# A change to a kernel

A Trainium2 kernel in Tile for eight cores. Each change is traced through the code before it is run; then its result is given, and at the end why.

## The inputs

From the reference program:

~~~python
kernel_name = 'mk_conv_preact_d2_conv_nchw256_cc35da'
~~~

The reference program's inputs, by name, type and shape, before any split over the cores:

~~~text
x: bfloat16 [8, 256, 64, 64]
L0_conv_w_qkv: bfloat16 [768, 256, 1, 1]
L0_conv_w_dw: bfloat16 [768, 1, 5, 5]
L0_conv_w_pw: bfloat16 [768, 8, 1, 1]
L0_conv_w_proj: bfloat16 [256, 512, 1, 1]
L1_conv_qkv_w: bfloat16 [768, 256]
L1_conv_out_w: bfloat16 [256, 256]
L1_conv_proj_lw: bfloat16 [64, 64]
L1_conv_proj_lb: bfloat16 [64]
~~~

## The kernel

This version passes the check below. Parts that the changes do not touch are left out, as marked.

~~~python
import concourse.bass as bass
import concourse.tile as tile
from concourse import mybir
from concourse.masks import make_identity
BF = mybir.dt.bfloat16
F32 = mybir.dt.float32
U32 = mybir.dt.uint32
AF = mybir.ActivationFunctionType
ALU = mybir.AluOpType
AX = mybir.AxisListType
PSUM = bass.MemoryType.PSUM
DRAM = bass.MemoryType.DRAM
class Evac:
# ... lines 14 to 24 left out
    def add(self, eng, ns):
        self.load[eng] += ns
# ... lines 27 to 51 left out
def gn_finish(nc, pool, pspool, mv, gmat, tag):
# ... lines 53 to 55 left out
    nc.vector.tensor_tensor(s[:, :, 1], s[:, :, 1], mv[:, :, 1], op=ALU.add)
    gp = pspool.tile([128, 512], F32, name=tag + "gp", tag="mm")
# ... lines 58 to 63 left out
    nc.vector.tensor_tensor(var[:], g[:, :, 0], g[:, :, 0], op=ALU.mult)
    nc.vector.tensor_tensor(var[:], g[:, :, 1], var[:], op=ALU.subtract)
    nc.vector.tensor_scalar(var[:], var[:], 1e-5, None, op0=ALU.add)
    nc.scalar.activation(var[:], var[:], AF.Ln)
    nc.scalar.activation(sc[:], var[:], AF.Exp, scale=-0.5)
    nc.vector.tensor_tensor(bi[:], g[:, :, 0], sc[:], op=ALU.mult)
    nc.vector.tensor_scalar(bi[:], bi[:], -1.0, None, op0=ALU.mult)
    return sc, bi
def load_wT(nc, ev, pool, pspool, ident, src_rows, nrow_tiles, ncol_tiles, dst, tag):
    for t in range(nrow_tiles):
        w = pool.tile([128, ncol_tiles * 128], BF, name=tag + "w", tag="wload", bufs=3)
        for po, n, ap in src_rows(t):
            nc.sync.dma_start(out=w[po:po + n, :], in_=ap)
        pt = pspool.tile([128, 4, 128], BF, name=tag + "pt", tag="mm")
        for c in range(ncol_tiles):
            nc.tensor.transpose(pt[:, c, :], w[:, c * 128:(c + 1) * 128], ident[:])
# ... lines 80 to 84 left out
def stage_l0(tc, nc, ev, ins, cst, x, x1, gst):
    ident, identf, gmat = cst["ident"], cst["identf"], cst["gmat"]
    eps15 = cst["eps15"]
    mask8 = cst["mask8"]
    with (
        tc.tile_pool(name="l0w", bufs=1) as wp,
        tc.tile_pool(name="l0d", bufs=1, space=DRAM) as dp,
        tc.tile_pool(name="l0o", bufs=1) as op_,
    ):
        wqkvT = wp.tile([128, 2, 768], BF, name="wqkvT")
        wprojT = wp.tile([128, 4, 256], BF, name="wprojT")
        aggq = op_.tile([128, 8, 1024], BF, name="aggq")
        qr = op_.tile([128, 2, QP], BF, name="qr")
        a1 = op_.tile([128, 2, 256], BF, name="a1")
        irep8 = op_.tile([128, 128, 8], BF, name="irep8")
        nc.gpsimd.tensor_copy(irep8[:], ident[:].unsqueeze(2).to_broadcast([128, 128, 8]))
        with (
            tc.tile_pool(name="l0a", bufs=1) as ap_,
            tc.tile_pool(name="l0ps", bufs=6, space=PSUM) as ps,
            tc.tile_pool(name="l0kv", bufs=1, space=PSUM) as pkv,
        ):
            sc, bi = group_norm(nc, ev, ap_, ps, x, None, gmat, "g1")
            xn = ap_.tile([128, 2, 4096], BF, name="xn")
            for t in range(2):
                nc.vector.tensor_scalar(xn[:, t, :], x[:, t, :], sc[:, t:t + 1], bi[:, t:t + 1], op0=ALU.mult, op1=ALU.add)
# ... lines 110 to 115 left out
            for t in range(6):
                pt = ps.tile([128, 2, 128], BF, name="wpt", tag="mm")
                for c in range(2):
                    nc.tensor.transpose(pt[:, c, :], wraw[:, t, c * 128:(c + 1) * 128], ident[:])
                o = t * 128
                while o < (t + 1) * 128:
                    h, r = divmod(o, 24)
                    part, j = divmod(r, 8)
# ... lines 124 to 137 left out
            for t in range(2):
                pt = ps.tile([128, 4, 128], BF, name="wppt", tag="mm")
                for c in range(4):
                    nc.tensor.transpose(pt[:, c, :], wpraw[:, t, c * 128:(c + 1) * 128], ident[:])
# ... lines 142 to 151 left out
            for hh in range(2):
                nc.vector.tensor_scalar(pwx[:, :, hh, :], pwt[:], cst["parity"][:, hh:hh + 1], None, op0=ALU.mult)
# ... lines 154 to 156 left out
            nc.vector.tensor_copy(irep[:], ident[:].rearrange("p (s c) -> p s c", c=16).unsqueeze(2).to_broadcast([128, 8, 8, 16]))
            pwr = ap_.tile([128, 6, 8, 16], BF, name="pwr")
            nc.vector.tensor_copy(pwr[:], pwx[:].rearrange("p t a b -> p t (a b)").unsqueeze(2).to_broadcast([128, 6, 8, 16]))
            for t in range(6):
                pa = ps.tile([128, 512], F32, name="pa", tag="mm")
                for s in range(8):
                    nc.tensor.matmul(pa[:, s * 25:(s + 1) * 25], irep[:, s, :, :].rearrange("p j c -> p (j c)"), dwt[:, t, :], start=True, stop=True)
                for s in range(8):
                    nc.tensor.matmul(pa[:, 256 + s * 16:256 + (s + 1) * 16],
                                     pwr[:, t, :, :].rearrange("p j c -> p (j c)"),
                                     ident[:, s * 16:(s + 1) * 16], start=True, stop=True)
# ... lines 168 to 170 left out
            tmp = ap_.tile([128, 240, 4, 5], BF, name="dtmp", tag="win", bufs=2)
            dv = dwrep[:].rearrange("p s (y d) -> p (s y) d", d=5)
            nc.gpsimd.tensor_tensor(
                tmp[:],
                dv.unsqueeze(2).to_broadcast([128, 240, 4, 5]),
                cst["toep"][:].unsqueeze(1).to_broadcast([128, 240, 4, 5]), op=ALU.mult)
            with nc.allow_low_precision("one nonzero term per sum"):
                nc.vector.tensor_reduce(dall[:], tmp[:], axis=AX.X, op=ALU.add)
            dall_v = dall[:].rearrange("p (s y) w -> p s (y w)", y=5)
            qstore = dp.tile([6, 128, QP], BF, name="qstore")
# ... lines 181 to 187 left out
            akv = [ap_.tile([128, 8, 4, 257], BF, name=f"akv{i}", tag="akv", bufs=2) for i in range(2)]
# ... lines 189 to 197 left out
            def proj_tile(idx):
# ... lines 199 to 203 left out
                for ch in range(8):
                    pp = ps.tile([128, 512], F32, name="pp", tag="mm")
                    for c in range(2):
                        nc.tensor.matmul(pp[:], wqkvT[:, c, t * 128:(t + 1) * 128], xn[:, c, ch * 512:(ch + 1) * 512], start=(c == 0), stop=(c == 1))
                    ev.copy(v[:, :, 2 + ch * 8:10 + ch * 8, 0:16], pp[:].rearrange("p (h b f) -> p f h b", f=4, b=16))
                nc.sync.dma_start(out=qstore[t], in_=q)
                win = ap_.tile([128, 8, PH], BF, name="win", tag="win", bufs=2)
# ... lines 211 to 220 left out
                cw = ap_.tile([128, 8, 20, 16], BF, name="cw", tag="cw", bufs=2)
                nc.gpsimd.tensor_tensor(
                    cw[:],
                    dall_v[:, t * 8:(t + 1) * 8, :].unsqueeze(3).to_broadcast([128, 8, 20, 16]),
                    pwrep[:, t * 8:(t + 1) * 8, :].unsqueeze(2).to_broadcast([128, 8, 20, 16]), op=ALU.mult)
                cws[t] = cw
            def conv_kv(idx):
# ... lines 228 to 232 left out
                for m in range(8):
                    pc = ps.tile([128, 512], F32, name="pc", tag="mm")
# ... lines 235 to 247 left out
            def kv2_acc(half):
                b = akv[half]
                for m in range(8):
                    for w in range(4):
                        nc.tensor.matmul(kv2[:, half, :], b[:, m, w, 0:128], b[:, m, w, 128:257],
                                         start=(m == 0 and w == 0 and half == 0), stop=(m == 7 and w == 3), skip_group_check=True)
            def conv_q(t):
                win, cw = wins[t], cws[t]
                wv = win[:].rearrange("p s (h b) -> p s h b", b=PITCH)
                for pr in range(4):
                    for nh in range(2):
                        pc = ps.tile([128, 512], F32, name="pq", tag="mm")
# ... lines 260 to 269 left out
            def kv1_tiles(lo, hi):
                for t in range(lo, hi):
                    pk = ps.tile([128, 512], F32, name="pk", tag="mm")
# ... lines 273 to 277 left out
                    for hf in range(2):
                        nc.tensor.matmul(kv1[:, hf, :], b[:, hf * 128:(hf + 1) * 128], b[:, 256 + hf * 129:256 + (hf + 1) * 129],
                                         start=(t == 0 and hf == 0), stop=(t == 31), skip_group_check=True)
            def fold(kv, hf, woff, tag):
                m1 = ap_.tile([128, 128], BF, name=tag + "m", tag="m1", bufs=2)
                nc.vector.tensor_tensor(m1[:], kv[:, hf, 0:128], mask8[:], op=ALU.mult)
                pt = ps.tile([128, 128], BF, name=tag + "t", tag="mm")
                nc.tensor.transpose(pt[:], m1[:], ident[:])
                m1T = ap_.tile([128, 128], BF, name=tag + "mT", tag="m1T", bufs=2)
                nc.vector.tensor_copy(m1T[:], pt[:])
                pa = ps.tile([128, 256], F32, name=tag + "a", tag="mm")
                nc.tensor.matmul(pa[:], m1T[:], wprojT[:, woff + hf, :], start=True, stop=True)
                return pa
            def branch1():
                ksc = ap_.tile([128, 2, 32], BF, name="ksc")
                nc.gpsimd.memset(ksc[:], 0.0)
                for hf in range(2):
                    nc.vector.tensor_scalar(ksc[:, hf, hf * 16:(hf + 1) * 16], mask8[:, ::8], kv1[:, hf, 128:129], None, op0=ALU.mult)
# ... lines 296 to 300 left out
                for bk in range(2):
                    pd = ps.tile([128, 512], F32, name="pd1", tag="mm")
# ... lines 303 to 306 left out
                    ln = ap_.tile([128, 512], F32, name="ln1", tag="ln", bufs=1)
                    nc.scalar.activation(ln[:], pd[:], AF.Ln, bias=eps15[:])
                    nc.scalar.activation(rc[:, bk, :], ln[:], AF.Exp, scale=-1.0)
                for j in range(8):
                    for hf in range(2):
                        pr = ps.tile([128, 512], F32, name="pr1", tag="mm")
# ... lines 313 to 315 left out
                        nc.vector.tensor_tensor(q, q, pr[:], op=ALU.mult)
            def branch2_w():
# ... lines 318 to 323 left out
                for tt in range(4):
                    nc.gpsimd.tensor_copy(irep2[:, tt, :, :, :], ident[:, tt * 32:(tt + 1) * 32].rearrange("p (s o) -> p s o", s=2).unsqueeze(2).to_broadcast([128, 2, 4, 16]))
                a2r = ap_.tile([128, 8, 256], BF, name="a2r")
                pk = ps.tile([128, 8], F32, name="pk2", tag="mm")
                for t in range(0, 8, 2):
                    pa = ps.tile([128, 2, 256], F32, name="pa2", tag="mm")
# ... lines 330 to 338 left out
                for w in range(4):
                    nc.vector.tensor_scalar(a2z[:, w, :, :], a2r[:], cst["wmask"][:, w:w + 1], None, op0=ALU.mult)
                ksc2 = ap_.tile([128, 8, 32], BF, name="ksc2")
                nc.gpsimd.memset(ksc2[:], 0.0)
                for t in range(8):
                    nc.vector.tensor_scalar(ksc2[:, t, (t % 2) * 16:(t % 2 + 1) * 16], mask8[:, ::8], kr[:, t:t + 1], None, op0=ALU.mult)
                return ksc2
            def branch2_q(ksc2):
                rc = ap_.tile([128, 2, 512], BF, name="rc2")
                for nh in range(2):
                    pd = ps.tile([128, 512], F32, name="pd2", tag="mm")
# ... lines 350 to 352 left out
                    ln = ap_.tile([128, 512], F32, name="ln2", tag="ln", bufs=1)
                    nc.scalar.activation(ln[:], pd[:], AF.Ln, bias=eps15[:])
                    nc.scalar.activation(rc[:, nh, :], ln[:], AF.Exp, scale=-1.0)
                for nh in range(2):
                    for t in range(8):
                        pr = ps.tile([128, 512], F32, name="pr2", tag="mm")
                        nc.tensor.matmul(pr[:], irep8[:, t * 16:(t + 1) * 16, :].rearrange("p a b -> p (a b)"), rc[:, nh, :], start=True, stop=True)
                        q = aggq[:, t, nh * 512:(nh + 1) * 512]
                        nc.vector.tensor_tensor(q, q, pr[:], op=ALU.mult)
            def final():
                for nh in range(2):
                    for ph in range(4):
                        j = ph * 2 + nh
                        for mt in range(2):
                            pj = ps.tile([128, 512], F32, name="pj", tag="mm")
# ... lines 368 to 373 left out
                            nc.vector.tensor_tensor(x1v, pj[:].rearrange("p (h b) -> p h b", b=16), xv, op=ALU.add)
                            nc.vector.bn_stats(gst["st"][:, mt, j, :], x1v)
                            nc.vector.tensor_reduce(gst["xbp"][:, mt, ph, nh * 32:(nh + 1) * 32], x1v, axis=AX.X, op=ALU.add)
# ... lines 377 to 389 left out
            a2z = ap_.tile([128, 4, 8, 256], BF, name="a2z", tag="akv", bufs=2)
            q1s = ap_.tile([128, 2, 4096], BF, name="q1s", tag="akv", bufs=2)
# ... lines 392 to 398 left out
def make_consts(tc, nc, pool):
    c = {}
    ident = pool.tile([128, 128], BF, name="ident")
    make_identity(nc, ident[:])
    identf = pool.tile([128, 128], F32, name="identf")
    make_identity(nc, identf[:])
    c["ident"], c["identf"] = ident, identf
# ... lines 406 to 411 left out
    nc.gpsimd.affine_select(v, v, pattern=[[-8, 16], [0, 8]], compare_op=ALU.is_ge, fill=0.0, base=0, channel_multiplier=1)
    nc.gpsimd.affine_select(v, v, pattern=[[8, 16], [0, 8]], compare_op=ALU.is_ge, fill=0.0, base=7, channel_multiplier=-1)
    c["mask8"] = m8
    g = pool.tile([128, 128], F32, name="gmat")
    nc.vector.tensor_scalar(g[:], m8[:], 0.125, None, op0=ALU.mult)
    c["gmat"] = g
    par = pool.tile([128, 2], F32, name="parity")
    with nc.allow_low_precision("0/1 sums"):
        nc.vector.tensor_reduce(par[:], m8[:].rearrange("p (a q e) -> p q a e", q=2, e=8)[:, :, :, 0:1].rearrange("p q a e -> p q (a e)"), axis=AX.X, op=ALU.add)
    c["parity"] = par
    tp = pool.tile([128, 4, 5], BF, name="toep")
    nc.gpsimd.memset(tp[:], 1.0)
    nc.gpsimd.affine_select(tp[:], tp[:], pattern=[[-16, 4], [-16, 5]], compare_op=ALU.is_ge, fill=0.0, base=0, channel_multiplier=1)
    nc.gpsimd.affine_select(tp[:], tp[:], pattern=[[16, 4], [16, 5]], compare_op=ALU.is_ge, fill=0.0, base=15, channel_multiplier=-1)
    c["toep"] = tp
    wm = pool.tile([128, 4], F32, name="wmask")
# ... lines 428 to 433 stand in the diff
        ksg = op_.tile([128, 64, 2, 64], BF, name="ksg")
        vsg = op_.tile([128, 2, 64, 64], BF, name="vsg")
        qc = op_.tile([128, 2, 4096], BF, name="qc")
        cq = op_.tile([128, 2, 4096], BF, name="cq")
        kq = op_.tile([128, 2, 64, 65], BF, name="kq")
        oht = op_.tile([128, 2, 64, 6], BF, name="oht")
        comp = op_.tile([128, 2, 64], BF, name="comp")
        woT = op_.tile([128, 4, 256], BF, name="woT")
# ... lines 442 to 447 stand in the diff
            tc.tile_pool(name="l1d", bufs=1, space=DRAM) as dp,
            tc.tile_pool(name="l1ps", bufs=8, space=PSUM) as ps,
        ):
            mv2 = ap_.tile([128, 2, 2], F32, name="mv2")
            for t in range(2):
                nc.vector.bn_aggr(mv2[:, t, :], gst["st"][:, t, :, :].rearrange("p a b -> p (a b)"))
            sc, bi = gn_finish(nc, ap_, ps, mv2, gmat, "g2")
            xn = ap_.tile([128, 2, 4096], BF, name="xn2")
            for ch in range(8):
                for t in range(2):
                    o = slice(ch * 512, (ch + 1) * 512)
                    nc.vector.tensor_scalar(xn[:, t, o], x1[:, t, o], sc[:, t:t + 1], bi[:, t:t + 1], op0=ALU.mult, op1=ALU.add)
            kvbT = ap_.tile([128, 128, 65], BF, name="kvbT")
            xb = ap_.tile([128, 2, 64], F32, name="xb")
            nc.vector.tensor_reduce(xb[:], gst["xbp"][:].rearrange("p t f n -> p t n f"), axis=AX.X, op=ALU.add)
            nc.vector.tensor_scalar(xb[:], xb[:], 1.0 / 64.0, None, op0=ALU.mult)
            for t in range(2):
                nc.vector.tensor_scalar(xb[:, t, :], xb[:, t, :], sc[:, t:t + 1], bi[:, t:t + 1], op0=ALU.mult, op1=ALU.add)
            w2T = ap_.tile([128, 2, 768], BF, name="w2T")
            wraw = ap_.tile([128, 6, 256], BF, name="wraw2", tag="wraw")
            nc.sync.dma_start(out=wraw[:], in_=ins["L1_conv_qkv_w"][:, :].rearrange("(t q) c -> q t c", q=128))
            for t in range(6):
                pt = ps.tile([128, 2, 128], BF, name="wpt2", tag="mm")
                for c in range(2):
                    nc.tensor.transpose(pt[:, c, :], wraw[:, t, c * 128:(c + 1) * 128], ident[:])
# ... lines 473 to 480 left out
            for t in range(2):
                pt = ps.tile([128, 4, 128], BF, name="wopt", tag="mm")
                for h in range(4):
                    nc.tensor.transpose(pt[:, h, :], wod[:, t, h, :, :].rearrange("p a b -> p (a b)"), ident[:])
# ... lines 485 to 489 left out
            nc.sync.dma_start(out=lb[:], in_=ins["L1_conv_proj_lb"][:].unsqueeze(1))
            for h2 in range(2):
                pw = ps.tile([128, 512], F32, name="pw2", tag="mm")
                nc.tensor.matmul(pw[:], pl[:].rearrange("p a b -> p (a b)"), woT[0:64, h2 * 2:h2 * 2 + 2, :].rearrange("p a b -> p (a b)"), start=True, stop=True)
                nc.scalar.copy(w2lT[:, h2 * 2:h2 * 2 + 2, :], pw[:].rearrange("p (a b) -> p a b", a=2))
            pb = ps.tile([128, 512], F32, name="pb2", tag="mm")
# ... lines 496 to 499 left out
            def topk():
                pq = ps.tile([128, 4, 64], F32, name="pqb", tag="mm")
# ... lines 502 to 509 left out
                for h2 in range(2):
                    pss = ps.tile([128, 512], F32, name="pss", tag="mm")
                    for hp in range(2):
                        nc.tensor.matmul(pss[0:64, hp * 64:(hp + 1) * 64], qkb[h2 * 64:(h2 + 1) * 64, hp, :], qkb[h2 * 64:(h2 + 1) * 64, 2 + hp, :], start=True, stop=True)
# ... lines 514 to 523 left out
                nc.vector.tensor_copy(ixf[:], ix8[:])
                oh = ap_.tile([64, 2, 6, 2, 64], BF, name="oh")
                for j in range(4):
                    nc.vector.tensor_tensor(oh[:, j // 2, :, j % 2, :], iota64[0:64, :].unsqueeze(1).to_broadcast([64, 6, 64]),
                                            ixf[:, j, 0:6].unsqueeze(2).to_broadcast([64, 6, 64]), op=ALU.is_equal)
                yield
                pt = ps.tile([128, 2, 6, 64], BF, name="poh", tag="mm")
                for h2 in range(2):
                    for t in range(6):
                        nc.tensor.transpose(pt[:, h2, t, :], oh[:, h2, t, :, :].rearrange("p a b -> p (a b)"), ident[0:64, 0:64])
                for h2 in range(2):
                    nc.vector.tensor_copy(oht[:, h2, :, :], pt[:, h2, :, :].rearrange("p t n -> p n t"))
                yield
                cs = ap_.tile([128, 2, 64], F32, name="cs")
                nc.vector.tensor_reduce(cs[:], oht[:], axis=AX.X, op=ALU.add)
# ... lines 539 to 544 stand in the diff
                    cur = []
                    if tp < 16:
                        for i in range(2):
                            t = tp * 2 + i
                            xs = [xn[:, c, t * 128:(t + 1) * 128] for c in range(2)]
                            p1 = ps.tile([128, 8, 64], F32, name="p1", tag="mm")
                            for c in range(2):
                                nc.tensor.matmul(p1[:].rearrange("p a b -> p (a b)"), xs[c], w2T[:, c, 0:512], start=(c == 0), stop=(c == 1))
                            mx = ap_.tile([128, 8], F32, name="mx", tag="mx", bufs=4)
                            nc.vector.tensor_reduce(mx[:], p1[:], axis=AX.X, op=ALU.max)
                            ev.add(0, 620)
                            nmx = ap_.tile([128, 8], F32, name="nmx", tag="nmx", bufs=4)
                            nc.gpsimd.tensor_scalar(nmx[:], mx[:], -1.0, None, op0=ALU.mult)
                            nc.gpsimd.tensor_copy(mq[:, t, :], nmx[:, 0:4])
                            p2 = ps.tile([128, 4, 64], F32, name="p2", tag="mm")
                            for c in range(2):
                                nc.tensor.matmul(p2[:].rearrange("p a b -> p (a b)"), xs[c], w2T[:, c, 512:768], start=(c == 0), stop=(c == 1))
                            ck = ap_.tile([128, 4, 64], BF, name="ck", tag="ck", bufs=5)
                            z = ap_.tile([128, 4], F32, name="z", tag="z", bufs=4)
                            for h in range(4):
                                nc.scalar.activation(ck[:, h, :], p1[:, 4 + h, :], AF.Exp, bias=nmx[:, 4 + h:5 + h], accum_out=z[:, h:h + 1])
                            ev.add(1, 1050)
                            v1 = ap_.tile([128, 4, 65], BF, name="v1", tag="v1", bufs=5)
                            rz = ap_.tile([128, 4], F32, name="rz", tag="rz", bufs=4)
                            nc.vector.reciprocal(rz[:], z[:])
                            nc.gpsimd.tensor_copy(v1[:, :, 64], rz[:])
                            nc.vector.tensor_tensor(v1[:, :, 0:64], p2[:], rz[:].unsqueeze(2).to_broadcast([128, 4, 64]), op=ALU.mult)
                            ev.add(0, 430)
                            cur.append((ck, v1))
                            yield
                    if pend is not None:
                        pkb = [ps.tile([128, 512], F32, name=f"pkb{b}", tag="mm") for b in range(2)]
                        for i in range(2):
                            ck, v1 = pend[i]
                            for hp in range(2):
                                for h2 in range(2):
                                    for b in range(2):
                                        h = hp * 2 + h2
                                        nc.tensor.matmul(pkb[b][h2 * 64:(h2 + 1) * 64, (i * 2 + hp) * 65:(i * 2 + hp + 1) * 65],
                                                         ck[b * 64:(b + 1) * 64, h, :], v1[b * 64:(b + 1) * 64, h, :], start=True, stop=True)
# ... lines 585 to 590 stand in the diff
                for c in range(2):
                    nc.gpsimd.tensor_copy(xnk[:, c, :, ch * 8:(ch + 1) * 8], xn[:, c, ch * 512:(ch + 1) * 512].rearrange("p (m k) -> p k m", k=64))
            def kvs_gen():
                for kp in range(32):
                    kv = kp % 2
                    k0 = (kp // 2) * 4
                    pk = ps.tile([128, 4, 128], F32, name="pks", tag="mm")
                    for kk in range(4):
                        for c in range(2):
                            for hp in range(2):
                                nc.tensor.matmul(pk[hp * 64:(hp + 1) * 64, kk, :], xnk[:, c, k0 + kk, :],
                                                 w2T[:, c, 256 + kv * 256 + hp * 128:256 + kv * 256 + (hp + 1) * 128],
# ... lines 603 to 608 stand in the diff
            tg, kgn, tk = tok_gen(), kvs_gen(), topk()
            for i in range(33):
                next(tg, None)
                if i >= 1:
                    next(tk, None)
                if i >= 8:
                    next(kgn, None)
                if i >= 26:
# ... lines 617 to 637 stand in the diff
                            nc.tensor.matmul(pq_[h2 * 64:(h2 + 1) * 64, tt * 128:(tt + 1) * 128], ident[:, j:j + 1].to_broadcast([128, 64]), mqT[:], start=False, stop=True, skip_group_check=True)
                    nc.scalar.activation(cq[:, hp, ch * 512:(ch + 1) * 512], pq_[:], AF.Exp)
                    ev.add(1, 520)
            for e0 in range(0, 65, 8):
                ne = min(8, 65 - e0)
                pcs = [ps.tile([128, 8, 64], F32, name=f"pcs{b}", tag="mm") for b in range(2)]
                for e in range(e0, e0 + ne):
                    for hp in range(2):
                        for h2 in range(2):
                            nc.tensor.matmul(pcs[hp][h2 * 64:(h2 + 1) * 64, e - e0, :], kvbT[hp * 64:(hp + 1) * 64, h2 * 64:(h2 + 1) * 64, e], comp[hp * 64:(hp + 1) * 64, h2, :], start=True, stop=True)
                for hp in range(2):
                    if e0 < 64:
# ... lines 650 to 666 stand in the diff
                    tc.keep_in_program_order(m)
                pin[0] = True
                return m
# ... lines 670 to 676 stand in the diff
                    for h2 in range(2):
                        yield PIN(nc.tensor.matmul(pg[h2 * 64:(h2 + 1) * 64, kk // 4, (kk % 4) * 96:(kk % 4 + 1) * 96],
# ... lines 679 to 685 stand in the diff
                    for tp in range(2):
                        yield PIN(nc.tensor.matmul(pg[tp * 64:(tp + 1) * 64, ee // 8, (ee % 8) * 48:(ee % 8 + 1) * 48],
                                         vsg[hp * 64:(hp + 1) * 64, h2, e0 + ee, :],
                                         oht[hp * 64:(hp + 1) * 64, h2, n0:n0 + 16, tp::2], start=True, stop=True))
            def gather(uk, uv, i):
                gens = []
                pgk = pgv = None
                if uk is not None:
                    if i == 0:
                        gk_start(uk)
                    pgk = T2("pgk")
                    gens.append(gk_mms(uk, i, pgk))
                if uv is not None:
                    if i == 0:
                        vgt[uv] = [mp.tile([128, 16, 3, 64], BF, name=f"vg{h}", tag="vg", bufs=4) for h in range(2)]
                    pgv = T2("pgv")
                    gens.append(gv_mms(uv, i, pgv))
                pin[0] = False
                while gens:
                    live = []
                    for x in gens:
                        r = next(x, None)
                        if r is not None and len(gens) == 2 and x is gens[1]:
                            next(x)
                        if r is not None:
                            live.append(x)
                    gens = live
                if uk is not None:
                    ev.copy(kgt[uk][:].rearrange("p n t (a k) -> p a k (n t)", k=4)[:, i * 2:i * 2 + 2, :, :],
                            pgk[:, :, 0:384].rearrange("p a (k x) -> p a k x", k=4))
                if uv is not None:
# ... lines 717 to 748 stand in the diff
                        o = (np_ * 3 + t3) * 64
                        for h2 in range(2):
                            r = slice(h2 * 64, (h2 + 1) * 64)
                            for tp in range(2):
                                nc.tensor.matmul(st[tp * 64:(tp + 1) * 64, h2, o:o + 64], kgt[u][r, n2 * 2 + np_, t3 * 2 + tp, :],
                                                 qc[r, hp, n * 64:(n + 1) * 64], start=False, stop=True, skip_group_check=True)
                pT = mp.tile([128, 2, 384], BF, name="pT", tag="pT", bufs=10)
                nc.scalar.activation(pT[:], st[:, :, 0:384], AF.Exp, scale=0.125)
                ev.add(1, 700)
                ptt.setdefault(u, []).append(pT)
            def alloc_o(g):
                osb[g] = (mp.tile([128, 4, 512], BF, name="osb", tag="osb", bufs=1),
# ... lines 761 to 773 stand in the diff
                for n2 in range(8):
                    for h2 in range(2):
                        rr = slice(h2 * 64, (h2 + 1) * 64)
                        for np_ in range(2):
                            n = g * 16 + n2 * 2 + np_
                            r = slice(np_ * 64, (np_ + 1) * 64)
                            l = kq[rr, hp, n, 0:64] if k == 1 else kq[rr, hp, n, 64:65].to_broadcast([64, 64])
                            nc.tensor.matmul(lab[r, h2, n2 * 64:(n2 + 1) * 64], l, cq[rr, hp, n * 64:(n + 1) * 64], start=True, stop=True)
                if k == 0:
                    recip(("l", u), lab)
                else:
# ... lines 785 to 791 stand in the diff
                        for t3 in range(3):
                            for np_ in range(2):
                                r = slice(np_ * 64, (np_ + 1) * 64)
                                rhs = ptt[u][n2][:, h2, (np_ * 3 + t3) * 64:(np_ * 3 + t3 + 1) * 64]
                                l = ones[:] if k == 0 else vgt[u][h2][:, n2 * 2 + np_, t3, :]
                                nc.tensor.matmul(oab[r, h2, n2 * 64:(n2 + 1) * 64], l, rhs, start=(t3 == 0), stop=(t3 == 2))
                    if k == 1:
                        nc.vector.tensor_tensor(osb[g][0][:, hp * 2 + h2, :], oab[:, h2, :], rbt[("s", u)][:, h2, :], op=ALU.mult)
                        ev.add(0, 600)
                if k == 0:
                    recip(("s", u), oab)
            yt = {}
            def outp(g, mt):
                n0 = g * 16
                if mt == 0:
                    yt[g] = mp.tile([128, 2, 16, 64], BF, name="y", tag="y", bufs=1)
                y = yt[g]
                f = T2("f")
                for h in range(8):
                    for np_ in range(2):
                        r = slice(np_ * 64, (np_ + 1) * 64)
                        w = woT if h < 4 else w2lT
                        nc.tensor.matmul(f[:, np_, :], w[r, h % 4, mt * 128:(mt + 1) * 128], osb[g][h // 4][r, h % 4, :], start=(h == 0), stop=(h == 7))
                for np_ in range(2):
                    nc.vector.scalar_tensor_tensor(
                        y[:, mt, np_::2, :], f[:, np_, :].rearrange("p (n q) -> p n q", q=64), bout[:, mt:mt + 1],
                        x1[:, mt, n0 * 64:(n0 + 16) * 64].rearrange("p (n q) -> p n q", q=64)[:, np_::2, :], op0=ALU.add, op1=ALU.add)
                    ev.add(0, 660)
# ... lines 820 to 851 stand in the diff
    c["iota64"] = io
def input_shard_spec():
    return {"x": (("core_a", "core_b", "hbm"), None, None, None)}
def kernel(tc, ins, outs):
    nc = tc.nc
    out = outs[0]
    with tc.tile_pool(name="c", bufs=1) as cp, tc.tile_pool(name="rv", bufs=1) as rp:
        cst = make_consts(tc, nc, cp)
        more_consts(tc, nc, cp, cst)
        nc.scalar.preload_act_table_set("natural_log_exp_and_others")
        ev = Evac(nc)
        gst = {"st": cp.tile([128, 2, 8, 6], F32, name="g2st"), "xbp": cp.tile([128, 2, 4, 64], F32, name="xbp")}
        x1 = cp.tile([128, 2, 4096], BF, name="x1")
        for t in range(2):
            nc.sync.dma_start(out=x1[:, t, :], in_=ins["x"][0, t * 128:(t + 1) * 128, :, :].rearrange("c h w -> c (h w)"))
        stage_l0(tc, nc, ev, ins, cst, x1, x1, gst)
        def emit_out(g, y, mp):
            for mt in range(2):
                every = mp.tile([128, 8, 1024], BF, name="every", tag="every", bufs=1)
# ... lines 871 to 878 left out
~~~

## The check

Each version is built for the chip and then run in the instruction-level simulator with its race detector on. The run must end, and the outputs must be finite and agree with the reference within bounds. A version can fail by a data race, a semaphore race, a deadlock, NaN or inf, wrong values, a read of memory that it has not written, or a refusal by the build. The simulator fills memory that was never written with NaN and refuses most reads of bytes that still belong to an earlier tile. Tile gives a tile its slot at its first write; tiles of one tag take their slots in the order in which the code first writes them, while other ready work may be reordered; a deadlock over slots is found when the kernel is built.

## Change 1, to the kernel above

~~~diff
--- before.py
+++ after.py
@@ -428,6 +428,8 @@
     nc.vector.tensor_reduce(wm[:], m8[:].rearrange("p (s w h e) -> p w s h e", s=2, w=4, e=8)[:, :, :, :, 0], axis=AX.XY, op=ALU.add)
     c["wmask"] = wm
     return c
+I32 = mybir.dt.int32
+SCORE_LIMIT2 = (8.0 * 60.0) ** 2
 def stage_l1(tc, nc, ev, ins, cst, x1, emit_out, gst):
     ident, identf, gmat, iota64 = cst["ident"], cst["identf"], cst["gmat"], cst["iota64"]
     with tc.tile_pool(name="l1o", bufs=1) as op_:
@@ -442,6 +444,9 @@
         w2lT = op_.tile([128, 4, 256], BF, name="w2lT")
         bout = op_.tile([128, 2], F32, name="bout")
         ones = op_.tile([128, 64], BF, name="ones")
+        nmT = op_.tile([128, 8, 128], BF, name="nmT")
+        flag = op_.tile([1, 1], I32, name="flag")
+        nc.gpsimd.memset(nmT[:], 0.0)
         nc.gpsimd.memset(ones[:], 1.0)
         with (
             tc.tile_pool(name="l1a", bufs=1) as ap_,
@@ -539,6 +544,15 @@
                 nc.vector.tensor_scalar(comp[:], cs[:], -1.0, 1.0, op0=ALU.mult, op1=ALU.add)
             kvb = ap_.tile([128, 2, 64, 65], BF, name="kvb")
             mq = ap_.tile([128, 32, 4], BF, name="mq")
+            kvd = dp.tile([128, 2, 64, 65], BF, name="kvd")
+            selq = ap_.tile([128, 16, 32], BF, name="selq")
+            nc.gpsimd.memset(selq[:], 0.0)
+            for h2 in range(2):
+                v = selq[h2 * 64:(h2 + 1) * 64, :, :]
+                nc.gpsimd.affine_select(v, v, pattern=[[-2, 16], [1, 32]], compare_op=ALU.not_equal, fill=1.0, base=-h2, channel_multiplier=0)
+            red = ap_.tile([128, 2], F32, name="red")
+            nc.gpsimd.memset(red[:], 0.0)
+            kacc = ap_.tile([128, 16], F32, name="kacc")
             def tok_gen():
                 pend = None
                 for tp in range(17):
@@ -585,6 +599,11 @@
                         for b in range(2):
                             m0 = (tp - 1) * 4 + b
                             ev.copy(kvb[:, :, m0:m0 + 3:2, :], pkb[b][:, 0:260].rearrange("p (i a e) -> p a i e", i=2, a=2))
+                        if tp % 4 == 0:
+                            ms = slice((tp - 4) * 4, tp * 4)
+                            nc.sync.dma_start(out=kvd[:, :, ms, :], in_=kvb[:, :, ms, :])
+                            for hp in range(2):
+                                nc.sync.dma_start(out=kvbT[hp * 64 + ms.start:hp * 64 + ms.stop, :, :], in_=kvd[:, hp, ms, :].rearrange("p m e -> m p e"))
                     pend = cur
             xnk = ap_.tile([128, 2, 64, 64], BF, name="xnk")
             for ch in range(8):
@@ -603,6 +622,9 @@
                                                  start=(c == 0), stop=(c == 1))
                     if kv == 0:
                         ev.copy(ksg[:, k0:k0 + 4, :, :].rearrange("p k h d -> p k (h d)"), pk[:])
+                        junk = ap_.tile([128, 512], BF, name="junk", tag="junk", bufs=2)
+                        nc.scalar.activation(junk[:], ksg[:, k0:k0 + 4, :, :].rearrange("p k h d -> p (k h d)"), AF.Square, accum_out=kacc[:, k0 // 4:k0 // 4 + 1])
+                        ev.add(1, 540)
                     else:
                         ev.copy(vsg[:, :, :, k0:k0 + 4].rearrange("p h e k -> p (h e) k"), pk[:].rearrange("p k x -> p x k"))
                     yield
@@ -617,21 +639,22 @@
                     next(kgn, None)
             for _ in tg:
                 pass
-            kvd = dp.tile([128, 2, 64, 65], BF, name="kvd")
-            nc.sync.dma_start(out=kvd[:].rearrange("p a m e -> p (a m e)"), in_=kvb[:].rearrange("p a m e -> p (a m e)"))
-            nc.sync.dma_start(out=kvbT[:], in_=kvd[:].rearrange("p a m e -> (a m) p e"))
             for _ in kgn:
                 pass
             ptm = ps.tile([128, 128], BF, name="ptm", tag="mm")
             nc.tensor.transpose(ptm[:], mq[:].rearrange("p a b -> p (a b)"), ident[:])
             mqT = ap_.tile([128, 128], BF, name="mqT")
             nc.vector.tensor_copy(mqT[:], ptm[:])
+            sqs = []
             for ch in range(8):
                 for hp in range(2):
                     pq_ = ps.tile([128, 512], F32, name="pqc", tag="mm")
                     for c in range(2):
                         nc.tensor.matmul(pq_[:], w2T[:, c, hp * 128:(hp + 1) * 128], xn[:, c, ch * 512:(ch + 1) * 512], start=(c == 0), stop=(c == 1), skip_group_check=True)
                     ev.copy(qc[:, hp, ch * 512:(ch + 1) * 512], pq_[:])
+                    sq = ap_.tile([128, 512], BF, name="sq", tag="sq", bufs=16)
+                    nc.gpsimd.tensor_tensor(sq[:], qc[:, hp, ch * 512:(ch + 1) * 512], qc[:, hp, ch * 512:(ch + 1) * 512], op=ALU.mult)
+                    sqs.append(sq)
                     for tt in range(4):
                         for h2 in range(2):
                             j = (ch * 4 + tt) * 4 + hp * 2 + h2
@@ -650,17 +673,23 @@
                         ev.copy(kq[:, hp, :, e0:e0 + ne], pcs[hp][:, 0:ne, :].rearrange("p e n -> p n e"))
                     else:
                         nc.vector.tensor_scalar(kq[:, hp, :, 64], pcs[hp][:, 0, :], 1e-6, None, op0=ALU.add)
-        with (
-            tc.tile_pool(name="l1m", bufs=1) as mp,
-            tc.tile_pool(name="l1mps", bufs=4, space=PSUM) as ps,
-        ):
-            mxs = [mp.tile([128, 2, 64], F32, name=f"mxs{i}") for i in range(2)]
-            for m in mxs:
-                nc.gpsimd.memset(m[:], 0.0)
-            def T2(name):
-                return ps.tile([128, 2, 512], F32, name=name, tag="t")
-            kgt, vgt, nmt, ptt = {}, {}, {}, {}
-            osb = {}
+            psq = ps.tile([128, 512], F32, name="psq", tag="mm")
+            for j in range(16):
+                nc.tensor.matmul(psq[0:32, :], selq[:, j, :], sqs[j][:], start=(j == 0), stop=(j == 15))
+            nc.vector.tensor_reduce(red[0:32, 0:1], psq[0:32, :], axis=AX.X, op=ALU.max)
+            nc.vector.tensor_reduce(red[:, 1:2], kacc[:], axis=AX.X, op=ALU.max)
+            prd = ps.tile([128, 2, 128], F32, name="prd", tag="mm")
+            for a in range(2):
+                nc.tensor.matmul(prd[0:1, a, :], red[:, a:a + 1], identf[:], start=True, stop=True)
+            rmx = ap_.tile([1, 2], F32, name="rmx")
+            nc.vector.tensor_reduce(rmx[:], prd[0:1, :, :], axis=AX.X, op=ALU.max)
+            unsafe = ap_.tile([1, 1], F32, name="unsafe")
+            nc.vector.tensor_tensor(unsafe[:], rmx[:, 0:1], rmx[:, 1:2], op=ALU.mult)
+            nc.vector.tensor_scalar(unsafe[:], unsafe[:], SCORE_LIMIT2, None, op0=ALU.is_gt)
+            nc.vector.tensor_copy(flag[:], unsafe[:])
+        def UG(u):
+            return u // 2, u % 2
+        def make_gather(mp, T2, kgt, vgt):
             pin = [False]
             def PIN(m):
                 if pin[0]:
@@ -670,7 +699,7 @@
             def gk_start(u):
                 kgt[u] = mp.tile([128, 16, 6, 64], BF, name="kg", tag="kg", bufs=2)
             def gk_mms(u, i, pg):
-                g, hp = divmod(u, 2)
+                g, hp = UG(u)
                 n0 = g * 16
                 for kk in range(8):
                     key = i * 8 + kk
@@ -679,7 +708,7 @@
                                          ksg[hp * 64:(hp + 1) * 64, key, h2, :],
                                          oht[hp * 64:(hp + 1) * 64, h2, n0:n0 + 16, :].rearrange("p n t -> p (n t)"), start=True, stop=True))
             def gv_mms(u, i, pg):
-                g, hp = divmod(u, 2)
+                g, hp = UG(u)
                 n0 = g * 16
                 e0, h2 = (i // 2) * 16, i % 2
                 for ee in range(16):
@@ -717,32 +746,55 @@
                     e0, h2 = (i // 2) * 16, i % 2
                     ev.copy(vgt[uv][h2][:].rearrange("p n t (a k) -> p a k (n t)", k=8)[:, e0 // 8:e0 // 8 + 2, :, :],
                             pgv[:, :, 0:384].rearrange("p a (k x) -> p a k x", k=8))
-            def maxpass(u, n2):
-                g, hp = divmod(u, 2)
-                p1 = T2("p1m")
-                for h2 in range(2):
-                    for np_ in range(2):
-                        n = g * 16 + n2 * 2 + np_
-                        nc.tensor.matmul(p1[np_ * 64:(np_ + 1) * 64, h2, 0:384], qc[h2 * 64:(h2 + 1) * 64, hp, n * 64:(n + 1) * 64],
-                                         kgt[u][h2 * 64:(h2 + 1) * 64, n2 * 2 + np_, :, :].rearrange("p t k -> p (t k)"), start=True, stop=True)
-                nc.vector.tensor_reduce(mxs[u % 2][:, :, n2], p1[:, :, 0:384], axis=AX.X, op=ALU.max)
-                ev.add(0, 870)
-            def maxfin(u):
-                mxb = mp.tile([128, 128], BF, name="mxb", tag="mxb", bufs=2)
-                nc.vector.tensor_scalar(mxb[:], mxs[u % 2][:].rearrange("p a b -> p (a b)"), -1.0, None, op0=ALU.mult)
-                pm = ps.tile([128, 128], BF, name="pm", tag="t")
-                nc.tensor.transpose(pm[:], mxb[:], ident[:])
-                nmt[u] = mp.tile([128, 128], BF, name="nmT", tag="nmT", bufs=2)
-                nc.vector.tensor_copy(nmt[u][:], pm[:])
-                ev.add(0, 300)
+            return gather
+        def scores_T(g, hp, n2, kg, p1):
+            for h2 in range(2):
+                for np_ in range(2):
+                    n = g * 16 + n2 * 2 + np_
+                    nc.tensor.matmul(p1[np_ * 64:(np_ + 1) * 64, h2, 0:384], qc[h2 * 64:(h2 + 1) * 64, hp, n * 64:(n + 1) * 64],
+                                     kg[h2 * 64:(h2 + 1) * 64, n2 * 2 + np_, :, :].rearrange("p t k -> p (t k)"), start=True, stop=True)
+        rv = nc.values_load(flag[0:1, 0:1], min_val=0, max_val=1)
+        with tc.If(rv != 0):
+            with (
+                tc.tile_pool(name="l1f", bufs=1) as mp,
+                tc.tile_pool(name="l1fps", bufs=4, space=PSUM) as ps,
+            ):
+                def T2(name):
+                    return ps.tile([128, 2, 512], F32, name=name, tag="t")
+                kgt = {}
+                gat = make_gather(mp, T2, kgt, {})
+                for u in range(8):
+                    g, hp = UG(u)
+                    for i in range(8):
+                        gat(u, None, i)
+                    mxs = mp.tile([128, 2, 64], F32, name="mxs", tag="mxs", bufs=2)
+                    nc.gpsimd.memset(mxs[:], 0.0)
+                    for n2 in range(8):
+                        p1 = T2("p1m")
+                        scores_T(g, hp, n2, kgt[u], p1)
+                        nc.vector.tensor_reduce(mxs[:, :, n2], p1[:, :, 0:384], axis=AX.X, op=ALU.max)
+                    mxb = mp.tile([128, 128], BF, name="mxb", tag="mxb", bufs=2)
+                    nc.vector.tensor_scalar(mxb[:], mxs[:].rearrange("p a b -> p (a b)"), -1.0, None, op0=ALU.mult)
+                    pm = ps.tile([128, 128], BF, name="pm", tag="t")
+                    nc.tensor.transpose(pm[:], mxb[:], ident[:])
+                    nc.vector.tensor_copy(nmT[:, u, :], pm[:])
+        with (
+            tc.tile_pool(name="l1m", bufs=1) as mp,
+            tc.tile_pool(name="l1mps", bufs=4, space=PSUM) as ps,
+        ):
+            def T2(name):
+                return ps.tile([128, 2, 512], F32, name=name, tag="t")
+            kgt, vgt, ptt = {}, {}, {}
+            osb = {}
+            gather = make_gather(mp, T2, kgt, vgt)
             def score(u, n2):
-                g, hp = divmod(u, 2)
+                g, hp = UG(u)
                 st = T2("st")
                 for h2 in range(2):
                     j = h2 * 64 + n2
                     r = slice(h2 * 64, (h2 + 1) * 64)
                     nc.tensor.matmul(st[:, h2, 0:384].rearrange("p (a t q) -> p a t q", a=2, t=3), ident[r, j:j + 1].to_broadcast([64, 128]),
-                                     nmt[u][r, :].rearrange("p (a q) -> p a q", a=2).unsqueeze(2).to_broadcast([64, 2, 3, 64]), start=True, stop=False, skip_group_check=True)
+                                     nmT[r, u, :].rearrange("p (a q) -> p a q", a=2).unsqueeze(2).to_broadcast([64, 2, 3, 64]), start=True, stop=False, skip_group_check=True)
                 for np_ in range(2):
                     n = g * 16 + n2 * 2 + np_
                     for t3 in range(3):
@@ -761,13 +813,13 @@
                           mp.tile([128, 4, 512], BF, name="olb", tag="olb", bufs=1))
             rbt = {}
             def recip(key, den):
-                rb = mp.tile([128, 2, 512], F32, name="rb", tag="rb", bufs=2)
+                rb = mp.tile([128, 2, 512], F32, name="rb", tag="rb", bufs=1)
                 nc.scalar.activation(rb[:], den[:], AF.Ln)
                 nc.scalar.activation(rb[:], rb[:], AF.Exp, scale=-1.0)
                 ev.add(1, 1900)
                 rbt[key] = rb
             def lin(u, k):
-                g, hp = divmod(u, 2)
+                g, hp = UG(u)
                 if g not in osb:
                     alloc_o(g)
                 lab = T2("lab")
@@ -785,7 +837,9 @@
                     nc.vector.tensor_tensor(osb[g][1][:, hp * 2:hp * 2 + 2, :], lab[:], rbt[("l", u)][:], op=ALU.mult)
                     ev.add(0, 1150)
             def av(u, k):
-                g, hp = divmod(u, 2)
+                g, hp = UG(u)
+                if g not in osb:
+                    alloc_o(g)
                 oab = T2("oab")
                 for h2 in range(2):
                     for n2 in range(8):
@@ -820,32 +874,23 @@
                 if mt == 1:
                     emit_out(g, y, mp)
             ev.load = [0.0, 0.0]
-            for i in range(8):
-                gather(0, None, i)
-            for i in range(8):
-                maxpass(0, i)
-            for s in range(9):
+            for s in range(-1, 9):
                 uk = s + 1 if s + 1 < 8 else None
-                uv = s if s < 8 else None
+                uv = s if 0 <= s < 8 else None
                 side = {}
                 if s >= 1:
                     p = s - 1
-                    side = {0: [lambda: av(p, 0)], 1: [lambda: lin(p, 0)], 2: [lambda: av(p, 1)], 3: [lambda: lin(p, 1)]}
+                    side = {0: [lambda: av(p, 0)], 1: [lambda: av(p, 1)], 2: [lambda: lin(p, 0)], 3: [lambda: lin(p, 1)]}
                     if p % 2 == 1:
-                        side[5] = [lambda: outp(p // 2, 0)]
+                        side[4] = [lambda: outp(p // 2, 0)]
                         side[6] = [lambda: outp(p // 2, 1)]
-                for i in range(8):
-                    if uk is not None or uv is not None:
-                        gather(uk, uv, i)
-                    if i == 0 and uv is not None:
-                        maxfin(uv)
-                    for f in side.get(i, []):
-                        f()
                 for i in range(8):
                     if uv is not None:
                         score(uv, i)
-                    if uk is not None:
-                        maxpass(uk, i)
+                    if uk is not None or uv is not None:
+                        gather(uk, uv, i)
+                    for f in side.get(i, []):
+                        f()
 def more_consts(tc, nc, pool, c):
     io = pool.tile([128, 64], F32, name="iota64")
     nc.gpsimd.iota(io[:], pattern=[[1, 64]], base=0, channel_multiplier=0, allow_small_or_imprecise_dtypes=True)
~~~

### Trace

1. Hunks in order, without judgement.
 - a) Constants `I32` and `SCORE_LIMIT2`.
 - b) `nmT` [128,8,128] BF and `flag` [1,1] I32 in `op_`; `nmT` is zeroed.
 - c) `kvd` is created earlier; `selq`, `red` and `kacc` are new in `ap_`.
 - d) `tok_gen` stores `kvb` in quarters to `kvd` and reads them into `kvbT`.
 - e) `kvs_gen` squares `ksg` with `accum_out` into `kacc`; tag `junk`.
 - f) The single kvd round trip is removed; `sq` (16 bufs) is new.
 - g) `psq`, `prd`, `rmx`, `unsafe` and `flag`.
 - h) `make_gather`, then `values_load`, `tc.If` and pools `l1f`/`l1fps`.
 - i) `score` reads `nmT[r, u, :]`; tag `rb` goes from 2 bufs to 1; `av` may call `alloc_o`.
 - j) The main loop runs s = -1..8 with scores before gathers; max passes leave it.

2. The quarters. `kvb` rows are `m0 = (tp - 1) * 4 + b`, then m0 and m0+2. At tp=4 rows 12..15 are written, completing 0..15, and `ms = slice((tp - 4) * 4, tp * 4)` is 0..16. At tp=8 it is 16..32; at tp=16, 48..64. tp=0 has `pend` None, so nothing is stored. The 33 calls of `next(tg, None)` exhaust the generator, so tp=16 runs. All four quarters are stored.

3. Does `kvbT` keep its layout? The old read was "(a m) p e", row a*64+m. The new destination `kvbT[hp * 64 + ms.start:hp * 64 + ms.stop]` takes `kvd[:, hp, ms, :]` as m p e: the same row. The 16-partition destination has m as its slowest dimension on both sides, so by the Trainium skill's rule k=16. Each DMA has 16*128 = 2048 runs of 65 elements, 128 per engine, far under 65,535. The DRAM read follows the DRAM write through a tracked tile, so the wait exists. This closes.

4. The selector. `pattern=[[-2, 16], [1, 32]]`, `base=-h2`, `not_equal`, fill 1: the expression is zero at column 2j+h2, and other entries keep the memset 0. `sqs` is appended with ch outer and hp inner, giving 16 entries. `psq[0:32, :]` accumulates j=0..15 with start only at j=0 in its own tile. Row 2j+h2 is the sum over 64 dims of q squared. `sq` has 16 buffers and 16 tiles, all written before the `psq` matmuls, so none waits for a slot held by a later reader.

5. `kacc`: `k0 = (kp // 2) * 4`, column k0//4 is 0..15, one per even kp, all written before `red[:, 1:2]` reads them. Each is a sum over 4 keys and 2 heads, hence an upper bound on one key's norm. `red` column 0 rows 32..127 keep the memset 0, so no NaN enters `prd`.

6. `prd`: two groups, both `start=True`, in one bank at disjoint columns, each one matmul. The PSUM page states that start clears bits and not data, so a=0 survives a=1. Operands are F32 from SBUF with K=128 and M=1; output is partition 0. The reduce over X gives [1,2]; `unsafe` is 0 or 1; the copy to I32 stays within `min_val=0, max_val=1`. VectorE reads only one PSUM input per instruction. Legal.

7. GpSimd operands added: `sq` reads `qc`, `affine_select` acts on `selq`, memsets act on SBUF. None touches PSUM. The `qc` bytes are written by `ev.copy` just above under the same name.

8. Is an unshifted exponent safe? With flag 0, |q|²|k|² ≤ 480², so 0.125·|score| ≤ 60, apart from BF rounding. exp(60) is about 1e26, within BF and F32, and the sum stays finite; exp(-60) is not zero. A common shift cancels between `pT` sum and product. With flag 1, all eight `nmT[:, u, :]` are written in the If. Either way `nmT` was set by the memset first, so `score` never reads unwritten bytes.

9. The If body. `gat(u, None, i)` allocates `kg` (2 bufs); `scores_T` reads `kgt[u]` after all eight i. `mxs` is zeroed, columns 0..7 filled, then negated, transposed and copied: the removed `maxpass`/`maxfin` algebra. `pm` shares tag `t`, as before. `l1fps` uses 4 tiles of 2 banks, 8 banks, and closes before `l1mps` opens. `flag` lies in `op_`, still open at `values_load`.

10. Main loop. s=-1: uk=0, uv None, only K gathers. s=0: `score(0,0)` reads `kgt[0]`, complete. In each step `kg` of s+1 takes the slot of s-1, whose scores were issued in step s-1. s=7: uk None, uv=7. s=8: only the sides for p=7. The lambdas bind `p` late but are called in the same s.

11. `pT` has 10 slots. In step s, eight belong to p; i=0 and i=1 take the other two; `av(p, 1)` at i=1 is the last reader of p's tiles; i=2 needs an eleventh after that. No cycle. `vg`: four slots cover p and s.

12. `rb` with one buffer: `av(p,0)` writes it, `av(p,1)` reads it, `lin(p,0)` writes anew, `lin(p,1)` reads. Had the old side order av, lin, av, lin stayed, the single slot would have deadlocked; the new order is av, av, lin, lin. `osb`: for even p `av(p,1)` is its first write, `alloc_o` now guarded in `av`; outp at i=4 and 6 reads after `lin(p,1)` at i=3 of odd p, before the next group's first write.

13. Space in `l1a`. Growth is sq 16384 + junk 2048 + selq 1024 + nmT 2048. Printed tiles total: `op_` 90,252, `c` about 20,700, `l1a` about 101,900, near 212,850 bytes before left-out tiles such as `wod`. That crosses 212,992 (208 KiB) once `wod` is added. But the passing main phase holds 88,200 + 20,700 + kg 24,576 + vg 24,576 + pT 15,360 + osb/olb 8,192 + rb 8,192 + y 8,192 + every 16,384 + 2,048, near 216,400. So the build's limit lies above 216,400 bytes, and 208 KiB cannot be the refusing line here. Left-out tiles prevent a final total; a refusal stays possible, not shown.

14. Weighing: no ordering, slot or value fault was found. The riskiest new access is `rb` at one slot, closed by `1: [lambda: av(p, 1)], 2: [lambda: lin(p, 0)]`; next is `score` on `nmT`, closed by `nc.gpsimd.memset(nmT[:], 0.0)`. The remaining doubt is SBUF space in `l1a`. The forecast is a pass.

Verdict before the run: it passes the check (chance of passing: 72 in 100).

### Result

The version was refused by the build.

~~~text
ValueError: Not enough space for pool "l1a" with 109.65625 kb per partition, max_allocated=0 in MemoryType.SB. There was 99.125 kb per partition left
Pool allocated at kernel.py:512
~~~

## Trying a fix

The message says that pool "l1a" needs 109.65625 kb per partition while 99.125 kb are left: 112,288 bytes against 101,504, short by 10,784. The change adds to this pool `sq` with `bufs=16`, 16 × 512 × 2 = 16,384 bytes, then `junk` 2,048, `selq` 1,024 and a few small tiles; `nmT` in the outer pool also takes 2,048 of what was left. The `sq` line alone exceeds the shortfall and sets off the refusal. A repair must free at least 10,784 bytes without dropping a square. `kvb` holds 2 × 64 × 65 × 2 = 16,640 bytes and is last read by the store at `tp` 16, before the first square. One tile of 16 × 512 squares fits its slot. Fewer `sq` buffers, with the `psq` matmuls moved into the loop, would instead keep `psq` open throughout the loop, holding a bank of tag `mm`.

~~~diff
--- before.py
+++ after.py
@@ -543,5 +543,5 @@
                 nc.vector.tensor_reduce(cs[:], oht[:], axis=AX.X, op=ALU.add)
                 nc.vector.tensor_scalar(comp[:], cs[:], -1.0, 1.0, op0=ALU.mult, op1=ALU.add)
-            kvb = ap_.tile([128, 2, 64, 65], BF, name="kvb")
+            kvb = ap_.tile([128, 2, 64, 65], BF, name="kvb", tag="kvb")
             mq = ap_.tile([128, 32, 4], BF, name="mq")
             kvd = dp.tile([128, 2, 64, 65], BF, name="kvd")
@@ -646,5 +646,5 @@
             mqT = ap_.tile([128, 128], BF, name="mqT")
             nc.vector.tensor_copy(mqT[:], ptm[:])
-            sqs = []
+            sqs = ap_.tile([128, 16, 512], BF, name="sqs", tag="kvb")
             for ch in range(8):
                 for hp in range(2):
@@ -653,7 +653,5 @@
                         nc.tensor.matmul(pq_[:], w2T[:, c, hp * 128:(hp + 1) * 128], xn[:, c, ch * 512:(ch + 1) * 512], start=(c == 0), stop=(c == 1), skip_group_check=True)
                     ev.copy(qc[:, hp, ch * 512:(ch + 1) * 512], pq_[:])
-                    sq = ap_.tile([128, 512], BF, name="sq", tag="sq", bufs=16)
-                    nc.gpsimd.tensor_tensor(sq[:], qc[:, hp, ch * 512:(ch + 1) * 512], qc[:, hp, ch * 512:(ch + 1) * 512], op=ALU.mult)
-                    sqs.append(sq)
+                    nc.gpsimd.tensor_tensor(sqs[:, ch * 2 + hp, :], qc[:, hp, ch * 512:(ch + 1) * 512], qc[:, hp, ch * 512:(ch + 1) * 512], op=ALU.mult)
                     for tt in range(4):
                         for h2 in range(2):
@@ -676,5 +674,5 @@
             psq = ps.tile([128, 512], F32, name="psq", tag="mm")
             for j in range(16):
-                nc.tensor.matmul(psq[0:32, :], selq[:, j, :], sqs[j][:], start=(j == 0), stop=(j == 15))
+                nc.tensor.matmul(psq[0:32, :], selq[:, j, :], sqs[:, j, :], start=(j == 0), stop=(j == 15))
             nc.vector.tensor_reduce(red[0:32, 0:1], psq[0:32, :], axis=AX.X, op=ALU.max)
             nc.vector.tensor_reduce(red[:, 1:2], kacc[:], axis=AX.X, op=ALU.max)
~~~

Removing the 16,384 bytes of `sq` brings "l1a" to 95,904 bytes, 5,600 below what was left. The slot of `kvb` passes to `sqs` once its last store has read it, and every square is written before `psq` reads it, so no slot cycle arises. The main pools shrink on balance through `rb`. The remaining risk is a fault the refusal hid, chiefly in `values_load`, the pools inside `tc.If`, or the single `rb` slot. Chance of passing: 77 in 100.

The patched version passed the check.

The run confirms that "l1a" now fits and that the kernel passes on the check's inputs. It does not show which value `flag` took, so it does not show that the body of `tc.If` ran. It tested the small edits only together, and the patched version was not run on a chip. The patch cures the fault: 16,384 bytes really go, and all sixteen squares stay. It gives up some freedom, since the first square must now wait for the last store that reads `kvb`. The printed code shows no other place to mend.

## Why change 1 failed

The rule that decides is the builder's: a pool must fit in what the open pools leave, and the Trainium skill's SBUF page puts the usable space at about 208 KiB, 212,992 bytes. All slots of a tag count for the whole pool, whether or not their tiles are live together. Before the change these lines were protected because the norms of `qc` and `ksg` were not computed in this phase, and `nmT` was a small tile of the later main pool.

On a chip. The build refuses this version, so no program exists and nothing reaches a chip.

The trace in hindsight. Step 13 went wrong. Its sum for `l1a`, 101,900 bytes, recounts correctly for the printed tiles, and it saw that `wod` crosses 212,992. It then dismissed 208 KiB by an inflated sum of the passing main phase. That sum counts 8,192 bytes for `y`, but `yt[g] = mp.tile([128, 2, 16, 64], BF, name="y", tag="y", bufs=1)` is 2,048 elements of two bytes, 4,096. Corrected, the phase comes to about 212,324 bytes, below 212,992, so it proves no larger limit.

The size of `wod` is likely 2,048 bytes: `wod[:, t, h, :, :]` is transposed for two `t` and four `h`, each into 128 rows, 1,024 elements in all. The printed total was only a few hundred bytes under the limit without it, so the refusal could be reached.

Step 12's aside that the old order with one `rb` slot "would have deadlocked" is not shown: `av(p, 1)` does not need the `rb` of `lin(p, 0)`, so as ready work it may run first and free the slot. The patched version passed with the new order and one slot, which leaves that aside untested.

To carry over. When a change adds tiles or buffers to a pool and the open pools nearly fill the memory, add the open pools in bytes against 208 KiB. Before using the passing kernel to raise that limit, recount each of its tiles with its printed dtype.
